# A change to a kernel

A Trainium2 kernel in raw Bass. Each change is traced through the code before it is run; then its result is given, and at the end why.

## The inputs

From the reference program:

~~~python
kernel_name = 'mk_flamingo_gated_d2_seqx_r4_1c288c'
~~~

The reference program's inputs, by name, type and shape:

~~~text
x: float32 [2, 512, 256]
ctx_768: float32 [2, 1024, 192]
mask_BxS2_bk0: bool [2, 1024]
g_xattn: float32 [2]
g_ffn: float32 [2]
L0_xattn_ln_x_g: float32 [192]
L0_xattn_ln_x_b: float32 [192]
L0_xattn_ln_l_g: float32 [256]
L0_xattn_ln_l_b: float32 [256]
L0_xattn_qn_g: float32 [64]
L0_xattn_kn_g: float32 [64]
L0_xattn_Wq: float32 [256, 256]
L0_xattn_Wkv: float32 [512, 192]
L0_xattn_Wlkv: float32 [512, 256]
L0_xattn_Wo: float32 [256, 256]
L0_xattn_bo: float32 [256]
L0_ffn_k0: bool [512, 1024]
L0_ffn_k1: bool [1024, 1024]
L0_ffn_k2: bool [1024, 256]
L0_ffn_s0: float32 []
L0_ffn_s1: float32 []
L0_ffn_s2: float32 []
L1_xattn_Wq: float32 [256, 1024]
L1_xattn_Wk: float32 [192, 1024]
L1_xattn_Wv: float32 [192, 1024]
L1_xattn_Wo: float32 [1024, 256]
L1_xattn_bo: float32 [256]
L1_ffn_gate_w: float32 [16, 256]
L1_ffn_gate_bias: float32 [16]
L1_ffn_w1: float32 [16, 192, 256]
L1_ffn_w2: float32 [16, 256, 192]
L1_ffn_w3: float32 [16, 192, 256]
L1_ffn_ws1: float32 [192, 256]
L1_ffn_ws2: float32 [256, 192]
L1_ffn_ws3: float32 [192, 256]
~~~

## The kernel

This version passes the check below. Parts that the changes do not touch are left out, as marked.

~~~python
from contextlib import ExitStack
import concourse.bass as bass
from concourse import mybir
from concourse.alu_op_type import AluOpType as ALU
F32 = mybir.dt.float32
F32R = mybir.dt.float32r
U8 = mybir.dt.uint8
U32 = mybir.dt.uint32
ACT = mybir.ActivationFunctionType
AX = mybir.AxisListType
P = 128
NB, S, D = 2, 512, 256
KT = D // P
TT = S // P
# ... lines 15 to 24 left out
FF = 1024
MT = FF // P
E, EI = 16, 192
ET = 26
LN_EPS = 1e-5
SCALE = DH ** -0.5
BIG = 3.0e38
NEXT_ORDER = [0, 2, 3, 1, 4, 5, 6, 7, 8, 9, 10, 11, 12, 13]
# ... lines 33 to 41 stand in the diff
W0 = {"q": 0, "lkv": 512, "kv": 1536, "wo": 2560}
W0_COLS = 3072
W1 = {"q": 0, "k": 512, "v": 1024, "wo": 1536}
W1_COLS = 2048
WE_COLS = 768
CHUNK = 1024
R_LN, R_W, R_XC = 0, 4096, 10240
# ... lines 49 to 51 left out
R_COLS = 40960
# ... lines 53 to 60 left out
def program(nc, stack, x_d, ctx_d, ctxT_d, mask_d, cst_d, bo_d, gbias_d, w0_d, k0_d, k1_d, k2_d, w1_d,
            gw_d, we_d, eye_d, ones_d, iota_d, out_d, comb_d):
    def sb(name, shape, dt=F32):
        return stack.enter_context(nc.sbuf_tensor(name, shape, dt))
    def sem(name):
        return stack.enter_context(nc.semaphore(name))
    R = sb("R", [P, R_COLS], F32R)
# ... lines 68 to 71 left out
    tg = sb("tg", [P, 8])
    bo = sb("bo", [P, D])
# ... lines 74 to 79 left out
    FA = sb("FA", [P, 4096])
    FB = sb("FB", [P, 2816])
    wst = sb("wst", [P, 2048])
# ... lines 83 to 86 left out
    LNH = R[:, R_LN:R_LN + 2048].rearrange("p (k n) -> p k n", k=KT)
    LNL = R[:, R_LN + 2048:R_LN + 4096].rearrange("p (k n) -> p k n", k=KT)
    XC0 = [R[:, R_XC + 2048 * j:R_XC + 2048 * (j + 1)].rearrange("p (k n) -> p k n", k=2) for j in range(2)]
    XC1 = [R[:, R_XC + 4096 * j:R_XC + 4096 * (j + 1)].rearrange("p (k n) -> p k n", k=2) for j in range(2)]
    zero = R[:, 9728:9728 + P]
    pair1_keys = [FA[:, 2560:3072], FA[:, 3584:4096]]
    WH = R[:, R_W:R_W + W0_COLS]
    WL = R[:, R_W + W0_COLS:R_W + 2 * W0_COLS]
# ... lines 95 to 102 left out
    PS = stack.enter_context(nc.psum_tensor("PS", [P, 8, 512], F32))
# ... lines 104 to 132 left out
    L0, L1 = Attention(0), Attention(1)
# ... lines 134 to 136 left out
    def key_low(eng, i, h):
        (rows, other), (p, cols) = halves[h], key_block(i)
        lo = L0.q_lo[rows, 2 * p + h, cols] if i < 2 else L0.k[other, 2 * p + h, cols]
        hi = (L0.q if i < 2 else L0.k)[rows, 2 * p + h, cols]
        return eng.tensor_tensor(lo, FA[rows, 512 * i:512 * i + 512], hi.bitcast(F32), ALU.subtract)
# ... lines 142 to 148 stand in the diff
    fw2 = R[:, 9216:9728].rearrange("p (r n) -> p r n", r=2)
    hf = FA[:, 0:1024].rearrange("p (r n) -> p r n", r=2)
    k0b = FA[:, 2560:3584].bitcast(U8).rearrange("p (k n) -> p k n", k=4)
    k12b = FB[:, 2048:2688].bitcast(U8).rearrange("p (r n) -> p r n", r=2)
    ew = [[R[:, R_W + 1536 * r + 768 * j:R_W + 1536 * r + 768 * (j + 1)] for j in range(2)] for r in range(2)]
# ... lines 154 to 162 left out
    comb_rows = [xs[0:E, :], FA[0:E, 3584:4096]]
    names = (
        "x_in0 x_in1 ctx_in mask_in cst_in bo_in w0_in0 w0_in1 w1_in k0_in k1_in0 k1_in1 ctxT_in0 ctxT_in1 gw_in we_in0 we_in1 comb_in0 comb_in1 "
        "comb_out stores zeroed gates bo_gated bo_added w0_split maskbias_ready "
        "ln_var ln_std ln_xn ln_turned ln_aff ln_hi ln_lo cx_var cx_std cx_xn cx_turned cx_aff cx_hi cx_lo "
# ... lines 168 to 174 stand in the diff
    def first(eng, name, value):
        if not isinstance(value, int) or value > 0:
            eng.wait_ge(s[name], value)
    class Steps:
        def __init__(self, eng, name):
            self.eng, self.sem, self.base, self.n = eng, s[name], 0, 0
# ... lines 181 to 183 left out
        def wait(self):
            self.eng.wait_ge(self.sem, self.base + self.n)
    mm = nc.tensor.matmul
    eye_ap = eye[:, :]
# ... lines 188 to 192 left out
    def group(out, passes, skip=False):
        for n, (a, b) in enumerate(passes):
            last = mm(out, a, b, start=(n == 0), stop=(n == len(passes) - 1), skip_group_check=skip)
        return last
# ... lines 197 to 199 left out
    def wpair(layer, name, kt, width, a, b, rows=P):
        lo, hi = wcol(layer, name, kt, width, a, b)
# ... lines 202 to 208 left out
    block = stack.enter_context(nc.Block())
    @block.sync
    def _(sp):
        sp.sem_inc(s["f3_done"], AHEAD_F3)
        sp.sem_inc(s["e_y"], AHEAD_Y)
        sp.sem_inc(s["g_done"], AHEAD_G)
        sp.dma_start(x[:, 0:TT, :], x_d[0].rearrange("(t p) n -> p t n", p=P)).then_inc(s["x_in0"], 16)
# ... lines 216 to 221 left out
        sp.dma_start(wst[:, 0:CHUNK], w0_d[:, 0:CHUNK]).then_inc(s["w0_in0"], 16)
        sp.dma_start(wst[:, CHUNK:2 * CHUNK], w0_d[:, CHUNK:2 * CHUNK]).then_inc(s["w0_in1"], 16)
        sp.dma_start(mask8, mask_d[0:1, :].partition_broadcast(P)).then_inc(s["mask_in"], 16)
        sp.dma_start(x[:, TT:2 * TT, :], x_d[1].rearrange("(t p) n -> p t n", p=P)).then_inc(s["x_in1"], 16)
        sp.dma_start(bo[:, :], bo_d[0:1, :].partition_broadcast(P)).then_inc(s["bo_in"], 16)
        sp.wait_ge(s["w0_split"], 1)
        sp.dma_start(wst[:, 0:CHUNK], w0_d[:, 2 * CHUNK:3 * CHUNK]).then_inc(s["w0_in0"], 16)
# ... lines 229 to 232 left out
        sp.wait_ge(s["bo_added"], NB)
        sp.dma_start(bo[:, :], bo_d[1:2, :].partition_broadcast(P)).then_inc(s["bo_in"], 16)
# ... lines 235 to 237 left out
        sp.wait_ge(s["ln_turned"], NB + 1)
        sp.dma_start(wst[:, 0:W1_COLS], w1_d[0]).then_inc(s["w1_in"], 16)
        sp.wait_ge(s["x_att"], 4)
        sp.wait_ge(s["maxed"], 2 * UNITS)
        def context_load(c):
            kt, h = c // 2, c % 2
            for to in ((0,) if kt == 0 else (0, DC1)):
# ... lines 245 to 262 stand in the diff
            sp.wait_ge(s["w1o_split"], g + 2)
            sp.dma_start(wst[:, 0:W1_COLS], w1_d[bass.ds(g + 2, 1)].rearrange("g p n -> (g p) n")).then_inc(s["w1_in"], 16)
        sp.wait_ge(s["w1o_split"], NG1)
        sp.dma_start(gst, gw_d).then_inc(s["gw_in"], 16)
# ... lines 267 to 292 left out
        for t in range(NB * TT):
            sp.wait_ge(s["out_ready"], t + 1)
            sp.dma_start(out_d[t // TT, (t % TT) * P:(t % TT) * P + P, :], x[:, t, :]).then_inc(s["stores"], 16)
        sp.wait_ge(s["stores"], 16 * NB * TT)
    @block.gpsimd
    def _(pool):
        step = Steps(pool, "pool_step")
        g = nc.gpsimd
        def split(hi, lo, src):
            step(g.tensor_scalar(hi, src, 1.0, 0.0, ALU.mult, ALU.add))
            step.wait()
            return g.tensor_tensor(lo, src, hi.bitcast(F32), ALU.subtract)
        def pair1_low(C, count):
            for n in range(2):
                pool.wait_ge(s["pj_hi"], count + n)
                for h, (rows, other) in enumerate(halves):
                    cols = slice(512 * n, 512 * n + 512)
                    g.tensor_tensor(L1.k[other, 2 + h, cols], pair1_keys[n][rows, :], L1.k[rows, 2 + h, cols].bitcast(F32),
                                    ALU.subtract).then_inc(s["k_lo"], 1)
                    pool.wait_ge(s["k_lo"], 4 * (C - 2) + 2 * n + h + 1)
        def stack_low(c, n):
            return g.tensor_scalar(WH[DC1:P, c:c + n], WL[DC1:P, c:c + n].bitcast(F32), 1.0, 0.0, ALU.mult, ALU.add)
        def copy_queries(L, C, count):
            name = "qk0_hi" if L.layer == 0 else "pj_hi"
            for slot in range(HG):
                if slot % 2 == 0:
                    pool.wait_ge(s[name], count[slot // 2])
                rows, other = halves[slot % 2]
                pool.sem_inc(s["pool_free"], 1)
                g.tensor_scalar(L.q[other, slot, :], L.q[rows, slot, :].bitcast(F32), 1.0, 0.0, ALU.mult,
                                ALU.add).then_inc(s["q_twice"], 1)
                pool.wait_ge(s["q_twice"], HG * C + slot + 1)
            pool.sem_inc(s["pool_free"], 1)
        def zero_spare_queries(L, count):
            for h, (rows, other) in enumerate(halves):
                spare = L.q_lo.rearrange("p (a h) n -> p h a n", h=2)[other, h]
                g.memset(spare.bitcast(F32), 0.0).then_inc(s["qlo_zeroed"], 1)
                pool.wait_ge(s["qlo_zeroed"], count + h + 1)
# ... lines 331 to 333 left out
        for c in range(W0_COLS // CHUNK):
# ... lines 335 to 337 left out
            if c == W0["kv"] // CHUNK + 1:
                step(last)
                step.wait()
# ... lines 341 to 344 left out
        for b in range(NB):
            pool.wait_ge(s["ln_xn"], 2 * b + 1)
            pool.wait_ge(s["bo_gated"], 1)
            for t in range(TT):
                last = g.tensor_tensor(x[:, b * TT + t, :], x[:, b * TT + t, :], bo[:, :], ALU.add)
            last.then_inc(s["bo_added"], 1)
            pool.wait_ge(s["cx_hi"], 4 * b + 4)
            pool.wait_ge(s["bo_added"], b + 1)
            g.tensor_scalar(XC0[0][DC1:P, 1, :], XC0[0][0:DC1, 1, :].bitcast(F32), 1.0, 0.0, ALU.mult,
                            ALU.add).then_inc(s["cx_twice"], 1)
            pool.wait_ge(s["cx_twice"], b + 1)
            copy_queries(L0, b, (8 * b + 2, 8 * b + 2))
            if b == 1:
                zero_spare_queries(L0, 2)
            for i in range(8):
                pool.wait_ge(s["qk0_hi"], 8 * b + i + 1)
                key_low(g, i, 1).then_inc(s["qk0_lo_pool"], 1)
                pool.wait_ge(s["qk0_lo_pool"], 8 * b + i + 1)
# ... lines 363 to 389 stand in the diff
            for t in range(TT):
# ... lines 391 to 401 stand in the diff
            pair1_low(2 * i + 1, 28 * i - 14 + 5)
            pool.wait_ge(s["w1_in"], 16 * i + 16)
            pool.wait_ge(s["pj_done"], 28 * i)
            n = W1["wo"]
            pool.sem_inc(s["pool_free"], 1)
            g.tensor_scalar(WH[:, 0:n], wst[:, 0:n], 1.0, 0.0, ALU.mult, ALU.add).then_inc(s["pool_step"], 1)
            pool.wait_ge(s["pool_step"], step.n + 3 * (i - 1) + 1)
            g.tensor_tensor(WL[:, 0:n], wst[:, 0:n], WH[:, 0:n].bitcast(F32), ALU.subtract).then_inc(s["pool_step"], 1)
            pool.wait_ge(s["pool_step"], step.n + 3 * (i - 1) + 2)
            pool.sem_inc(s["pool_free"], 1)
            stack_low(W1["k"] + 256, 256)
            stack_low(W1["v"] + 256, 256).then_inc(s["w1q_split"], 1)
            pool.wait_ge(s["w1q_split"], i + 1)
# ... lines 415 to 418 left out
            g.tensor_scalar(WH[:, n:W1_COLS], wst[:, n:W1_COLS], 1.0, 0.0, ALU.mult, ALU.add).then_inc(s["pool_step"], 1)
            pool.wait_ge(s["pool_step"], step.n + 3 * (i - 1) + 3)
            g.tensor_tensor(WL[:, n:W1_COLS], wst[:, n:W1_COLS], WH[:, n:W1_COLS].bitcast(F32),
                            ALU.subtract).then_inc(s["w1o_split"], 1)
            pool.wait_ge(s["w1o_split"], i + 1)
# ... lines 424 to 428 left out
        split(gw[0].rearrange("p k n -> p (k n)"), gw[1].rearrange("p k n -> p (k n)"), gst).then_inc(s["gw_split"], 1)
        pool.wait_ge(s["at_lo"], 4 + 4 * NG1)
        g.memset(comb, 1.0).then_inc(s["ones_set"], 1)
        base = step.n
        with pool.Fori(0, ET // 2) as i:
            for r in range(2):
# ... lines 435 to 439 left out
                g.tensor_scalar(ew[r][0][:, 0:512], est[:, r, 0:512], 1.0, 0.0, ALU.mult, ALU.add).then_inc(s["pool_step"], 1)
                pool.wait_ge(s["pool_step"], base + 4 * i + 2 * r + 1)
                g.tensor_tensor(ew[r][1][:, 0:512], est[:, r, 0:512], ew[r][0][:, 0:512].bitcast(F32),
                                ALU.subtract).then_inc(s["e_split_in"], 1)
                pool.wait_ge(s["e_y"], AHEAD_Y + 4 * i + 2 * r - 2)
                pool.sem_inc(s["pool_free"], 1)
                g.tensor_scalar(ew[r][0][:, 512:768], est[:, r, 512:768], 1.0, 0.0, ALU.mult, ALU.add).then_inc(s["pool_step"], 1)
# ... lines 447 to 450 left out
    def _(pe):
        def ln_turn(n, banks, tokens=xn):
            pe.wait_ge(s["ln_xn"], n)
            for kt in range(KT):
                for t in range(TT):
                    last = nc.tensor.transpose(PS[:, banks[kt], t * P:t * P + P], tokens[t][:, kt * P:kt * P + P], eye_ap)
            last.then_inc(s["ln_turned"], 1)
# ... lines 458 to 473 left out
        def attention(L, b, C, filler=None):
# ... lines 475 to 499 left out
            if L.layer == 0:
# ... lines 501 to 504 left out
                pe.wait_ge(s["qlo_zeroed"], 2 * b + 2)
# ... lines 506 to 512 left out
            for u in range(UNITS + 2):
# ... lines 514 to 519 left out
                if L.layer == 1 and u == 0:
                    pe.wait_ge(s["pj_lo"], 14 * (C - 1))
# ... lines 522 to 527 left out
                if L.layer == 0:
                    if u + 2 < UNITS:
                        scores(L, C, u + 2, 0)
                    elif filler:
                        filler(u)
# ... lines 533 to 540 stand in the diff
                    filler(u)
                if u + 2 < UNITS and L.layer == 0:
                    scores(L, C, u + 2, 1)
                    scores(L, C, u + 2, 2)
        def out_rows(L, C):
# ... lines 546 to 551 left out
        def out_project(L, b, C, parts=range(2), banks=(6, 7)):
            pe.wait_ge(s["at_lo"], 2 * C + 2)
            for w in parts:
                for e in range(2):
                    tt = 2 * w + e
# ... lines 557 to 573 left out
        for b in range(NB):
            pe.wait_ge(s["ln_lo"], 2 * b + 2)
# ... lines 576 to 587 left out
            for i in range(8):
                if i >= 4:
                    pe.wait_ge(s["qk0_sq"], 8 * b + i - 3)
                if i < 2:
                    passes = three([(wpair(0, "q", kt, 256, i * P, i * P + P), lat[kt]) for kt in range(KT)])
                else:
                    p, n = (i - 2) // 3, (i - 2) % 3
                    if n < 2:
                        passes = context_passes(0, "kv", 512, p * P, p * P + P, XC0, n * 512, n * 512 + 512, True)
                    else:
                        passes = three([(wpair(0, "lkv", kt, 512, p * P, p * P + P), lat[kt]) for kt in range(KT)])
# ... lines 599 to 602 left out
            def value_tile(t):
                if t >= 3:
                    pe.wait_ge(s["v0_lo"], 12 * b + t - 2)
                if t < CT:
                    passes = context_passes(0, "kv", 512, 256, 512, XC0, t * P, t * P + P, False)
                else:
                    c = (t - CT) * P
                    passes = three([((LNH0[:, kt, c:c + P], LNL0[:, kt, c:c + P]), wpair(0, "lkv", kt, 512, 256, 512))
                                    for kt in range(KT)])
                group(PS[:, 5 + t % 3, 0:256], passes).then_inc(s["v0_done"], 1)
# ... lines 613 to 637 left out
        pe.wait_ge(s["fw0_ready"], KT)
        for j in range(2 * MT):
# ... lines 640 to 642 left out
                ln_turn(2 * NB + 2, LN_BANKS[1])
            if m == 0:
                pe.wait_ge(s["ln_lo"], 2 * NB + 2 * (h + 1))
            if j >= 4:
                pe.wait_ge(s["f_act"], j - 3)
# ... lines 648 to 681 stand in the diff
                if freed[n]:
                    pe.wait_ge(s["pj_lo"], J0 + freed[n])
                out = PS[:, banks[n], :]
                if j < 2:
                    passes = three([(wpair(1, "q", kt, 256, j * P, j * P + P),
                                     (LNH[:, kt, b * S:b * S + S], LNL[:, kt, b * S:b * S + S])) for kt in range(KT)])
                elif j < 6:
                    p, c = (j - 2) // 2, NCTX * b + (j - 2) % 2 * 512
                    passes = context_passes(1, "k", 256, p * P, p * P + P, XC1, c, c + 512, True)
                else:
                    c = NCTX * b + (j - 6) * P
# ... lines 693 to 698 stand in the diff
                c = t * P
                passes = three([((LNH[:, kt, c:c + P], LNL[:, kt, c:c + P]), (gw[0][:, kt, :], gw[1][:, kt, :]))
                                for kt in range(KT)])
                last = group(PS[:, 3, t * E:t * E + E], passes)
            last.then_inc(s["gate_done"], 1)
        def block(C, b, wo=None, wq=None, late=True, more=True):
            J1 = 14 * (C - 1)
            def fill(u):
                if late and u in (3, 5):
                    w = u // 2 - 1
                    if w == 0 and wo is not None:
                        pe.wait_ge(s["w1o_split"], wo)
# ... lines 711 to 717 stand in the diff
                elif more and u == UNITS - 1:
                    project(1 - b, J1, range(1, 4))
            attention(L1, b, C, fill)
            if not more:
# ... lines 722 to 736 left out
            first_scores(C + 1, J1, 1)
        def first_scores(C, J1, u):
            if u == 0:
                pe.wait_ge(s["q_twice"], HG * C + HG // 2)
# ... lines 741 to 760 stand in the diff
            block(2 * i + 4, 0)
        block(2 * NG1 + 1, 1, wo=NG1, more=False)
        def zero_banks(w):
            return mm(PS[:, w, :], zero, LNH[:, 0, 0:512], start=True, stop=False, skip_group_check=True)
        def gate_up(j, tile, r, h):
# ... lines 766 to 768 left out
            for part in (1, 0):
# ... lines 770 to 773 left out
                group(PS[:, 2 * h + part, :], three(pairs)).then_inc(s["g_done" if part == 0 else "u_done"], 1)
        def down(j, tile, r, h):
# ... lines 776 to 778 left out
            for tt in range(TT):
                T = TT * h + tt
# ... lines 781 to 814 left out
        base = 2 * ET - 4
# ... lines 816 to 820 left out
    def _(act):
        a_ = nc.scalar.activation
        col = {n: cst[:, i:i + 1] for i, n in enumerate(CONST)}
        def ln_root(n, cols=TT):
            act.wait_ge(s["ln_var"], n)
            a_(rstd[:, 8:8 + cols], rstd[:, 0:cols], ACT.Sqrt).then_inc(s["ln_std"], 1)
        def ln_split(n, b, dst, banks=None):
            act.wait_ge(s["ln_turned"], n)
            for kt in range(KT):
                a_(dst[:, kt, b * S:b * S + S], PS[:, (banks or LN_BANKS[b])[kt], :], ACT.Copy).then_inc(s["ln_hi"], 1)
# ... lines 831 to 840 left out
        def attention(L, b, C, filler=None):
# ... lines 842 to 897 left out
        for b in range(NB):
# ... lines 899 to 911 left out
            a_(rr[:, 64:128], PS[:, 4, 0:64], ACT.Sqrt).then_inc(s["qk0_norm"], 1)
            def value_hi(t):
                act.wait_ge(s["v0_done"], 12 * b + t + 1)
                a_(L0.v[:, t, :, 0:DH], PS[:, 5 + t % 3, 0:256].rearrange("p (h c) -> p h c", h=HG),
                   ACT.Copy).then_inc(s["v0_hi"], 1)
            for t in range(3):
                value_hi(t)
            for i in range(8):
                value_hi(3 + i)
                act.wait_ge(s["qk0_scaled"], 8 * b + i + 1)
                p, cols = key_block(i)
# ... lines 923 to 939 left out
        for j in range(2 * MT):
            if j == 2:
                ln_root(2 * NB + 2)
            elif j == 6:
                ln_split(NB + 2, 1, LNH)
# ... lines 945 to 956 stand in the diff
                act.wait_ge(s["pj_done"], J0 + n + 1)
                src = PS[:, banks[n], :]
                if j < 6:
                    for h, (rows, other) in enumerate(halves):
                        if j < 2:
                            ins = a_(L1.q[rows, 2 * j + h, :], src[rows, :], ACT.Copy, scale=SCALE)
                        else:
                            p, c = (j - 2) // 2, (j - 2) % 2 * 512
                            ins = a_(L1.k[rows, 2 * p + h, c:c + 512], src[rows, :], ACT.Copy)
                else:
                    ins = a_(L1.v[:, j - 6, :, 0:DH], src[:, 0:256].rearrange("p (h c) -> p h c", h=HG), ACT.Copy)
                if j in (4, 5):
# ... lines 969 to 977 stand in the diff
                    ln_root(4 * NB + 1)
            attention(L1, b, C, fill)
            if not more:
                ln_split(3 * NB + 1, 0, LNH)
                out_hi(L1, b, C)
                return
            project_hi(C + 1, J1, range(4, 6))
            exp(L1, C + 1, 0)
# ... lines 986 to 1000 stand in the diff
        block(2 * NG1 + 1, 1, more=False)
        def job(j, c):
            act.wait_ge(s["g_done"], AHEAD_G + j + 1)
            a_(silu[:, c % 2, :], PS[:, 2 * (c % 2), :], ACT.Silu).then_inc(s["e_silu"], 1)
            act.wait_ge(s["e_full"], j + 1)
            act.wait_ge(s["e_y"], AHEAD_Y + j - 1)
            a_(eh[:, c % 2, 0, :], hful[:, c % 2, :], ACT.Copy).then_inc(s["e_hi"], 1)
# ... lines 1008 to 1011 left out
        a_(wst[:, 1728:1856], PS[:, 3, 0:P], ACT.Sigmoid).then_inc(s["gate_sig"], 1)
# ... lines 1013 to 1018 left out
    def _(dve):
        step = Steps(dve, "dve_step")
        v = nc.vector
        def inc(ins, name):
            ins.then_inc(s[name], 1)
        def statistics(src, tiles, means, var, inv):
# ... lines 1025 to 1027 left out
            step.wait()
# ... lines 1029 to 1031 left out
            step.wait()
            step(v.tensor_scalar(var, means[:, 0:tiles, 1], LN_EPS, None, ALU.add))
            step.wait()
            return v.reciprocal(inv, var)
        def norm_statistics(src):
            inc(statistics(src, TT, mv, rstd[:, 4:8], rstd[:, 0:TT]), "ln_var")
        def norm_apply(n, src, dst=xn):
            dve.wait_ge(s["ln_std"], n)
            for t in range(TT):
                last = v.tensor_scalar(dst[t], src(t), mv[:, t, 0:1], rstd[:, 8 + t:9 + t], ALU.subtract, ALU.mult)
            inc(last, "ln_xn")
        def norm(n, src, dst=xn):
            norm_statistics(src)
            norm_apply(n, src, dst)
# ... lines 1046 to 1054 left out
        def x_tiles(b):
            return lambda t: x[:, b * TT + t, :]
        def split_norm(n, b, banks=None):
            for kt in range(KT):
                dve.wait_ge(s["ln_hi"], 2 * (n - 1) + kt + 1)
                cols = slice(b * S, b * S + S)
                inc(v.tensor_tensor(LNL[:, kt, cols], PS[:, (banks or LN_BANKS[b])[kt], :], LNH[:, kt, cols].bitcast(F32), ALU.subtract), "ln_lo")
# ... lines 1062 to 1078 left out
        def attention(L, b, C, filler=None):
            U0, K0 = UNITS * C, BLOCKS * C
            G0 = L.ng * UNITS * C if L.layer == 0 else 32 * C + 32
            def split(u):
                for g_ in range(L.ng):
                    dve.wait_ge(s["p_hi"], G0 + L.ng * u + g_ + 1)
                    hi, lo = (L.pt[j][:, (u // 2) % 2, 4 * g_:4 * g_ + 4, (u % 2) * P:(u % 2) * P + P] for j in range(2))
                    turned = L.turn(u, g_).rearrange("p (t n) -> p t n", t=4)
                    inc(v.tensor_tensor(lo, turned, hi.bitcast(F32), ALU.subtract), "p_lo")
# ... lines 1088 to 1133 left out
        def out_add(L, b, C, parts=range(2), banks=(6, 7)):
# ... lines 1135 to 1152 left out
        def context_lo(b, i):
            gg, kt = i // 2, i % 2
            rows = P if kt == 0 else DC1
            cols = slice(gg * 512, gg * 512 + 512)
# ... lines 1157 to 1170 left out
        inc(v.tensor_scalar(bo[:, :], bo[:, :], tg[:, 0:1], None, ALU.mult), "bo_gated")
# ... lines 1172 to 1175 left out
        for b in range(NB):
# ... lines 1177 to 1223 left out
            dve.wait_ge(s["bo_added"], b + 1)
# ... lines 1225 to 1237 left out
            else:
                dve.wait_ge(s["k0_in"], 16)
                for kt in range(KT):
                    inc(v.tensor_tensor(fw0[:, kt, :], k0b[:, kt, :], k0b[:, KT + kt, :], ALU.subtract), "fw0_ready")
# ... lines 1242 to 1261 stand in the diff
                last = v.scalar_tensor_tensor(xt, PS[:, 4 + w, :], tg[:, gate:gate + 1], xt, ALU.mult, ALU.add)
                if name == "out_ready":
                    last.then_inc(s[name], 2)
            return last
        def project_lo(J0, jobs, order=NEXT_ORDER, banks=NEXT_BANKS):
            for n in jobs:
                j = order[n]
                dve.wait_ge(s["pj_hi"], J0 + n + 1)
                if j in (4, 5):
                    dve.wait_ge(s["pj_lo"], J0 + n)
                    dve.sem_inc(s["pj_lo"], 1)
                    continue
                src = PS[:, banks[n], :]
                if j < 6:
                    for h, (rows, other) in enumerate(halves):
                        if j < 2:
                            ins = v.scalar_tensor_tensor(L1.q_lo[rows, 2 * j + h, :], src[rows, :], SCALE,
                                                         L1.q[rows, 2 * j + h, :].bitcast(F32), ALU.mult, ALU.subtract)
                        else:
                            p, cols = (j - 2) // 2, slice((j - 2) % 2 * 512, (j - 2) % 2 * 512 + 512)
                            ins = v.tensor_tensor(L1.k[other, 2 * p + h, cols], src[rows, :],
                                                  L1.k[rows, 2 * p + h, cols].bitcast(F32), ALU.subtract)
                else:
# ... lines 1285 to 1293 stand in the diff
                    project_lo(J1, {UNITS: range(2), UNITS + 1: range(2, 4)}.get(u, ()))
                elif u == 7:
                    dve.wait_ge(s["x_att"], 2 * C)
                    norm_statistics(x_tiles(0))
                elif u == 10:
                    dve.wait_ge(s["k_lo"], 4 * (C - 1))
                    norm_apply(4 * NB + 1, x_tiles(0), late0)
            attention(L1, b, C, fill)
            if not more:
                split_norm(3 * NB + 1, 0)
                out_norm(L1, C)
                out_lo(L1, b, C)
                out_add(L1, b, C)
                return
            project_lo(J1, range(4, 6))
            maximum(L1, C + 1, 0)
            out_norm(L1, C)
# ... lines 1311 to 1337 stand in the diff
            block(2 * i + 4, 0)
        block(2 * NG1 + 1, 1, more=False)
        def job(j, c, comb_seen):
            r, h = c // 2, c % 2
# ... lines 1342 to 1353 left out
        dve.wait_ge(s["ln_turned"], 3 * NB + 1)
# ... lines 1355 to 1365 left out
        def do(ins):
            step(ins)
            step.wait()
# ... lines 1369 to 1437 left out
def kernel(**inputs):
# ... lines 1439 to 1442 left out
    def pack(*parts):
        out = []
        for w in parts:
            rows, cols = w.shape
# ... lines 1447 to 1496 left out
~~~

## The check

Each version is built for the chip and then run in the instruction-level simulator with its race detector on. The run must end, and the outputs must be finite and agree with the reference within bounds. A version can fail by a data race, a semaphore race, a deadlock, NaN or inf, wrong values, a read of memory that it has not written, or a refusal by the build. The simulator fills memory that was never written with NaN and refuses most reads of bytes that still belong to an earlier tile.

## Change 1, to the kernel above

~~~diff
--- before.py
+++ after.py
@@ -33,9 +33,11 @@
 NEXT_BANKS = [0, 1, 3, 4, 6, 3, 4, 6, 7, 3, 4, 6, 7, 2]
 NEXT_FREED = [0, 0, 0, 0, 0, 3, 4, 5, 0, 6, 7, 8, 9, 0]
 AHEAD_F3, AHEAD_Y, AHEAD_G = 2, 4, 4
-FIRST_ORDER = [2, 3, 6, 7, 4, 5, 8, 9, 10, 11, 12, 13, 0, 1]
-FIRST_BANKS = [0, 1, 2, 3, 0, 1, 2, 3, 0, 1, 2, 3, 2, 3]
-FIRST_FREED = [0, 0, 0, 0, 1, 2, 3, 4, 5, 6, 7, 8, 9, 10]
+FIRST_ORDER = [2, 3, 4, 5, 0, 1, 6, 7, 8, 9, 10, 11, 12, 13]
+FIRST_BANKS = [2, 3, 2, 3, 2, 3, 5, 2, 3, 5, 2, 5, 2, 5]
+FIRST_FREED = [0, 0, 1, 2, 0, 0, 0, 5, 6, 7, 8, 10, 11, 12]
+HIDDEN_TURN = (2, 3)
+CONTEXT_AT = {1: 0, 3: 2, 11: 1, 14: 3}
 SPARE_BANKS = (5, 7)
 CTX_BANKS = [3, 4, 2, 5]
 LN_BANKS = [(0, 1), (6, 7)]
@@ -142,7 +144,9 @@
     maskbias = FB[:, 0:NCTX]
     mask8 = FB[:, NK0:NK0 + 256].bitcast(U8)
     at32 = FB[:, 1792:2816].rearrange("p (j n) -> p j n", j=2)
-    h1 = [R[:, 18432 + 8192 * j:18432 + 8192 * (j + 1)].rearrange("p (k n) -> p k n", k=MT) for j in range(2)]
+    h1 = [[R[:, 18432 + 4096 * j:18432 + 4096 * (j + 1)].rearrange("p (k n) -> p k n", k=MT) for j in (2 * h, 2 * h + 1)]
+          for h in range(2)]
+    mid_rows = [FB[:, D * t:D * t + D] for t in range(TT)]
     fw0 = R[:, 34816:36864].rearrange("p (k n) -> p k n", k=KT)
     fw1 = R[:, 36864:38912].rearrange("p (r k n) -> p r k n", r=2, k=MT)
     fh2 = R[:, 38912:40960].rearrange("p (r j n) -> p r j n", r=2, j=2)
@@ -168,7 +172,7 @@
         "qk0_done qk0_raw qk0_sq qk0_ss qk0_norm qk0_rr qk0_spread qk0_rb qk0_scaled qk0_hi qk0_lo qk0_lo_pool v0_done v0_hi v0_lo "
         "scored_context scored maxed expd turned p_hi p_lo pv_done o_tmp o_sum rsum rspread rbc at_norm at_hi at_lo wo_done x_att "
         "q_twice k_lo cx_twice pj_done pj_hi pj_lo w1q_split w1o_split xc_lo "
-        "fw0_ready fw1_ready f1_done f2_done f_act f_hi f_lo f3_done x_ffn "
+        "fw0_ready fw1_ready f1_done f2_done f_act f_hi f_lo f3_done x_ffn ln_half "
         "ones_set gw_split gate_done gate_sig rt_comb rt_turned rt_copied e_split_in e_split_out g_done u_done e_comb e_silu e_full e_hi e_lo e_y "
         "out_ready qlo_zeroed xc_zeroed dve_step pool_step pool_free").split()
     s = {n: sem(n) for n in names}
@@ -245,18 +249,18 @@
                 rows = P if kt == 0 else DC1
                 sp.dma_start(FB[to:to + rows, 1024 * h:1024 * h + 1024],
                              ctxT_d[kt * P:kt * P + rows, h * 1024:h * 1024 + 1024]).then_inc(s[f"ctxT_in{h}"], 16)
-        def ffn_load(m):
-            sp.dma_start(k12b[:, m % 2, 0:FF], k1_d[m]).then_inc(s[f"k1_in{m % 2}"], 16)
-            sp.dma_start(k12b[:, m % 2, FF:FF + D], k2_d[m]).then_inc(s[f"k1_in{m % 2}"], 16)
+        def ffn_load(j):
+            sp.dma_start(k12b[:, j % 2, 0:FF], k1_d[j % MT]).then_inc(s[f"k1_in{j % 2}"], 16)
+            sp.dma_start(k12b[:, j % 2, FF:FF + D], k2_d[j % MT]).then_inc(s[f"k1_in{j % 2}"], 16)
         for c in range(2):
             context_load(c)
             ffn_load(c)
-        for c in range(2):
-            sp.wait_ge(s["xc_lo"], c + 1)
-            context_load(c + 2)
-        for m in range(2, MT):
-            sp.wait_ge(s["fw1_ready"], m - 1)
-            ffn_load(m)
+        for j in range(2, 2 * MT):
+            sp.wait_ge(s["fw1_ready"], j - 1)
+            ffn_load(j)
+            if j in (4, 14):
+                sp.wait_ge(s["xc_lo"], 1 if j == 4 else 3)
+                context_load(2 if j == 4 else 3)
         sp.wait_ge(s["w1o_split"], 1)
         sp.dma_start(wst[:, 0:W1_COLS], w1_d[1]).then_inc(s["w1_in"], 16)
         with sp.Fori(0, NG1 - 2) as g:
@@ -363,27 +367,6 @@
         pool.wait_ge(s["at_lo"], 4)
         pool.wait_ge(s["wo_done"], 4)
         g.memset(zero.bitcast(F32), 0.0).then_inc(s["zeroed"], 1)
-        for m in range(MT):
-            pool.wait_ge(s[f"k1_in{m % 2}"], 32 * (m // 2 + 1))
-            if m >= 2:
-                pool.wait_ge(s["f3_done"], AHEAD_F3 + 2 * m - 2)
-            step(g.tensor_scalar(fw1[:, m % 2].rearrange("p k n -> p (k n)"), k12b[:, m % 2, 0:FF], 2.0, -1.0, ALU.mult, ALU.add))
-            step.wait()
-            g.tensor_scalar(fw2[:, m % 2], k12b[:, m % 2, FF:FF + D], 2.0, -1.0, ALU.mult, ALU.add).then_inc(s["fw1_ready"], 1)
-            if m == 1:
-                for c in range(4):
-                    kt, h = c // 2, c % 2
-                    pool.wait_ge(s[f"ctxT_in{h}"], 16 if kt == 0 else 48)
-                    cols = slice(1024 * h, 1024 * h + 1024)
-                    split(XC1[0][:, kt, cols], XC1[1][:, kt, cols], FB[:, cols]).then_inc(s["xc_lo"], 1)
-                pool.wait_ge(s["w1_in"], 16)
-                n = W1["wo"]
-                step(split(WH[:, 0:n], WL[:, 0:n], wst[:, 0:n]))
-                step.wait()
-                stack_low(W1["k"] + 256, 256)
-                stack_low(W1["v"] + 256, 256).then_inc(s["w1q_split"], 1)
-                pool.wait_ge(s["w1q_split"], 1)
-                split(WH[:, n:W1_COLS], WL[:, n:W1_COLS], wst[:, n:W1_COLS]).then_inc(s["w1o_split"], 1)
         def add_bias(b):
             pool.wait_ge(s["ln_xn"], 2 * NB + NB + b + 1)
             pool.wait_ge(s["bo_gated"], 2)
@@ -391,11 +374,43 @@
                 last = g.tensor_tensor(x[:, b * TT + t, :], x[:, b * TT + t, :], bo[:, :], ALU.add)
             last.then_inc(s["bo_added"], 1)
             pool.wait_ge(s["bo_added"], NB + b + 1)
-        pool.wait_ge(s["f2_done"], 2 * MT)
-        zero_spare_queries(L1, 4)
-        add_bias(0)
-        pair1_low(2, 5)
-        copy_queries(L1, 2, (14, 14))
+        for j in range(2 * MT):
+            r, n = j % 2, 512 * (j - 5)
+            pool.wait_ge(s[f"k1_in{r}"], 32 * (j // 2 + 1))
+            if j >= 2:
+                pool.wait_ge(s["f3_done"], AHEAD_F3 + j - 1)
+            step(g.tensor_scalar(fw1[:, r].rearrange("p k n -> p (k n)"), k12b[:, r, 0:FF], 2.0, -1.0, ALU.mult, ALU.add))
+            step.wait()
+            g.tensor_scalar(fw2[:, r], k12b[:, r, FF:FF + D], 2.0, -1.0, ALU.mult, ALU.add).then_inc(s["fw1_ready"], 1)
+            if j in CONTEXT_AT:
+                kt, h = CONTEXT_AT[j] // 2, CONTEXT_AT[j] % 2
+                pool.wait_ge(s[f"ctxT_in{h}"], 16 if kt == 0 else 48)
+                for c in range(1024 * h, 1024 * h + 1024, 512):
+                    cols = slice(c, c + 512)
+                    last = split(XC1[0][:, kt, cols], XC1[1][:, kt, cols], FB[:, cols])
+                last.then_inc(s["xc_lo"], 1)
+            elif j in (5, 6, 7):
+                pool.wait_ge(s["w1_in"], 16)
+                step(split(WH[:, n:n + 512], WL[:, n:n + 512], wst[:, n:n + 512]))
+                step.wait()
+                if j == 7:
+                    stack_low(W1["k"] + 256, 256)
+                    stack_low(W1["v"] + 256, 256).then_inc(s["w1q_split"], 1)
+                    pool.wait_ge(s["w1q_split"], 1)
+            elif j == 9:
+                n = W1["wo"]
+                split(WH[:, n:W1_COLS], WL[:, n:W1_COLS], wst[:, n:W1_COLS]).then_inc(s["w1o_split"], 1)
+            elif j == 10:
+                pool.wait_ge(s["fw1_ready"], j + 1)
+                pool.wait_ge(s["f2_done"], MT)
+                zero_spare_queries(L1, 4)
+            elif j == 12:
+                add_bias(0)
+            elif j == 13:
+                pool.wait_ge(s["fw1_ready"], j + 1)
+                pair1_low(2, 3)
+        pool.wait_ge(s["fw1_ready"], 2 * MT)
+        copy_queries(L1, 2, (5, 6))
         add_bias(1)
         with pool.Fori(1, NG1) as i:
             copy_queries(L1, 2 * i + 1, (28 * i - 14 + 1, 28 * i - 14 + 4))
@@ -533,8 +548,6 @@
                 if u == 2:
                     if L.layer == 0:
                         first(pe, "x_att", 2 * C)
-                    else:
-                        pe.wait_ge(s["ln_lo"], 4 * NB + 4)
                 if u >= 2:
                     values(u // 2 - 1, u % 2)
                 if L.layer == 1 and filler:
@@ -648,34 +661,6 @@
             passes = [(fw0[:, kt, m * P:m * P + P], X[:, kt, h * 512:h * 512 + 512])
                       for kt in range(KT) for X in (LNH, LNL)]
             group(PS[:, j % 4, :], passes).then_inc(s["f1_done"], 1)
-        pe.wait_ge(s["zeroed"], 1)
-        for w in range(4):
-            last = mm(PS[:, 4 + w, :], zero, LNH[:, 0, 0:512], start=True, stop=False, skip_group_check=True)
-        pe.wait_ge(s["f_lo"], 2 * MT)
-        def ffn2(j, m, r, h):
-            if h == 0:
-                pe.wait_ge(s["fw1_ready"], m + 1)
-            pe.wait_ge(s["f_act"], 2 * MT + j - 3)
-            passes = [(fw1[:, r, kt, :], X[:, kt, h * 512:h * 512 + 512]) for kt in range(MT) for X in h1]
-            group(PS[:, (2 * r + h) % 4, :], passes).then_inc(s["f2_done"], 1)
-        def ffn3(j, r, h):
-            pe.wait_ge(s["f_lo"], 2 * MT + j + 1)
-            for tt in range(TT):
-                T = TT * h + tt
-                for part in range(2):
-                    last = mm(PS[:, 4 + T // 2, (T % 2) * D:(T % 2) * D + D], fh2[:, h, part, tt * P:tt * P + P],
-                              fw2[:, r, :], start=False, stop=False, skip_group_check=True)
-            last.then_inc(s["f3_done"], 1)
-        ffn2(0, 0, 0, 0)
-        with pe.Fori(0, MT // 2 - 1) as i:
-            for c in range(4):
-                ffn2(4 * i + c + 1, 2 * i + (c + 1) // 2, ((c + 1) // 2) % 2, (c + 1) % 2)
-                ffn3(4 * i + c, c // 2, c % 2)
-        base = 2 * MT - 4
-        for c in range(4):
-            if c < 3:
-                ffn2(base + c + 1, MT - 2 + (c + 1) // 2, (c + 1) // 2, (c + 1) % 2)
-            ffn3(base + c, c // 2, c % 2)
         def project(b, J0, jobs, order=NEXT_ORDER, banks=NEXT_BANKS, freed=NEXT_FREED):
             for n in jobs:
                 j = order[n]
@@ -693,6 +678,47 @@
                     passes = context_passes(1, "v", 256, 0, 256, XC1, c, c + P, False)
                     out = out[:, 0:256]
                 group(out, passes).then_inc(s["pj_done"], 1)
+        pe.wait_ge(s["zeroed"], 1)
+        for w in range(4):
+            last = mm(PS[:, 4 + w, :], zero, LNH[:, 0, 0:512], start=True, stop=False, skip_group_check=True)
+        def ffn2(j):
+            h, r = j // MT, j % 2
+            if j % MT == 0:
+                pe.wait_ge(s["f_lo"], MT * (h + 1))
+            pe.wait_ge(s["fw1_ready"], j + 1)
+            pe.wait_ge(s["f_act"], 2 * MT + j - (3 if j < 2 else 1))
+            passes = [(fw1[:, r, kt, :], X[:, kt, :]) for kt in range(MT) for X in h1[h]]
+            group(PS[:, r, :], passes).then_inc(s["f2_done"], 1)
+        def ffn3(j):
+            h, r = j // MT, j % 2
+            pe.wait_ge(s["f_lo"], 2 * MT + j + 1)
+            for tt in range(TT):
+                T = TT * h + tt
+                for part in range(2):
+                    last = mm(PS[:, 4 + T // 2, (T % 2) * D:(T % 2) * D + D], fh2[:, r, part, tt * P:tt * P + P],
+                              fw2[:, r, :], start=False, stop=False, skip_group_check=True)
+            last.then_inc(s["f3_done"], 1)
+        def first_project(jobs):
+            project(0, 0, jobs, FIRST_ORDER, FIRST_BANKS, FIRST_FREED)
+        ffn2(0)
+        for j in range(2 * MT):
+            if j + 1 < 2 * MT:
+                ffn2(j + 1)
+            ffn3(j)
+            if j == 8:
+                pe.wait_ge(s["w1q_split"], 1)
+                pe.wait_ge(s["xc_lo"], 2)
+                pe.wait_ge(s["f_act"], 2 * MT)
+            if 8 <= j < 12:
+                first_project(range(j - 8, j - 7))
+            elif j == 12:
+                pe.wait_ge(s["pj_lo"], 4)
+                ln_turn(3 * NB + 1, HIDDEN_TURN)
+            elif j == 14:
+                pe.wait_ge(s["ln_lo"], 4 * NB + 2)
+                first_project(range(4, 5))
+            elif j == 15:
+                first_project(range(5, 6))
         def router(b):
             pe.wait_ge(s["ln_lo"], 6 * NB + 2 * (b + 1))
             for t in range(TT * b, TT * b + TT):
@@ -711,7 +737,18 @@
                     if w == 1:
                         pe.wait_ge(s["x_att"], 2 * C - 1)
                     out_project(L1, 1 - b, C - 1, (w,), (5, 5))
+                if not late and u in (5, 7):
+                    kt = u // 2 - 2
+                    pe.wait_ge(s["ln_xn"], 3 * NB + 2)
+                    if kt == 1:
+                        pe.wait_ge(s["ln_lo"], 4 * NB + 3)
+                    for t in range(TT):
+                        last = nc.tensor.transpose(PS[:, 5, t * P:t * P + P], mid_rows[t][:, kt * P:kt * P + P], eye_ap)
+                    last.then_inc(s["ln_turned" if kt else "ln_half"], 1)
                 if more and u == UNITS - 2:
+                    if not late:
+                        pe.wait_ge(s["ln_lo"], 4 * NB + 4)
+                        pe.wait_ge(s["xc_lo"], 4)
                     if wq is not None:
                         pe.wait_ge(s["w1q_split"], wq)
                     project(1 - b, J1, range(1))
@@ -741,20 +778,15 @@
             pe.wait_ge(s["pj_lo"], J1 + (11 if u else 3))
             for n in range(L1.nb):
                 scores(L1, C, u, n)
-        pe.wait_ge(s["w1q_split"], 1)
-        pe.wait_ge(s["xc_lo"], 4)
+        pe.wait_ge(s["x_ffn"], 1)
+        first_project(range(6, 8))
+        pe.wait_ge(s["qlo_zeroed"], 6)
         pe.wait_ge(s["f_act"], 4 * MT)
-        project(0, 0, range(12), FIRST_ORDER, FIRST_BANKS, FIRST_FREED)
-        pe.wait_ge(s["pj_lo"], 10)
-        ln_turn(3 * NB + 1, LN_BANKS[0])
-        pe.wait_ge(s["ln_lo"], 4 * NB + 2)
-        project(0, 0, range(12, 14), FIRST_ORDER, FIRST_BANKS, FIRST_FREED)
-        pe.wait_ge(s["x_ffn"], NB)
-        pe.wait_ge(s["pj_lo"], 14)
-        pe.wait_ge(s["qlo_zeroed"], 6)
+        pe.wait_ge(s["pj_lo"], 5)
         first_scores(NB, 0, 0)
+        first_project(range(8, 14))
         first_scores(NB, 0, 1)
-        ln_turn(3 * NB + 2, SPARE_BANKS)
+        pe.wait_ge(s["x_ffn"], 2)
         block(2, 0, late=False)
         with pe.Fori(0, NG1 - 1) as i:
             block(2 * i + 3, 1, wo=i + 1, wq=i + 2)
@@ -945,12 +977,9 @@
             act.wait_ge(s["f1_done"], j + 1)
             if j >= 2:
                 act.wait_ge(s["f_lo"], j - 1)
+            h, m = j // MT, j % MT
+            a_(h1[h][0][:, m, :], PS[:, j % 4, :], ACT.Relu, scale=tg[:, 4:5]).then_inc(s["f_hi"], 1)
             a_(hf[:, j % 2, :], PS[:, j % 4, :], ACT.Relu, scale=tg[:, 4:5]).then_inc(s["f_act"], 1)
-        with act.Fori(0, MT // 2) as i:
-            for c in range(4):
-                act.wait_ge(s["f2_done"], 4 * i + c + 1)
-                act.wait_ge(s["f_lo"], 2 * MT + 4 * i + c - 1)
-                a_(hf[:, c % 2, :], PS[:, c, :], ACT.Relu, scale=tg[:, 5:6]).then_inc(s["f_act"], 1)
         def project_hi(C, J0, jobs, order=NEXT_ORDER, banks=NEXT_BANKS):
             for n in jobs:
                 j = order[n]
@@ -969,9 +998,30 @@
                     first(act, "k_lo", 4 * (C - 2))
                     ins = a_(pair1_keys[j - 4], src, ACT.Copy)
                 ins.then_inc(s["pj_hi"], 1)
-        def block(C, b, more=True):
+        def first_hi(jobs):
+            project_hi(NB, 0, jobs, FIRST_ORDER, FIRST_BANKS)
+        for j in range(2 * MT):
+            act.wait_ge(s["f2_done"], j + 1)
+            act.wait_ge(s["f3_done"], AHEAD_F3 + j - 1)
+            a_(fh2[:, j % 2, 0, :], PS[:, j % 2, :], ACT.Relu, scale=tg[:, 5:6]).then_inc(s["f_hi"], 1)
+            act.wait_ge(s["f_lo"], 2 * MT + j - 1)
+            a_(hf[:, j % 2, :], PS[:, j % 2, :], ACT.Relu, scale=tg[:, 5:6]).then_inc(s["f_act"], 1)
+            if 9 <= j < 13:
+                first_hi(range(j - 9, j - 8))
+            if j == 10:
+                ln_root(3 * NB + 1)
+            elif j == 13:
+                ln_split(2 * NB + 1, 0, LNH, HIDDEN_TURN)
+        def block(C, b, late=True, more=True):
             J1 = 14 * (C - 1)
             def fill(u):
+                if not late:
+                    if u == 3:
+                        ln_root(3 * NB + 2)
+                    elif u in (6, 8):
+                        kt = u // 2 - 3
+                        act.wait_ge(s["ln_turned" if kt else "ln_half"], 2 * NB + 2 if kt else 1)
+                        a_(LNH[:, kt, S:2 * S], PS[:, 5, :], ACT.Copy).then_inc(s["ln_hi"], 1)
                 if more:
                     project_hi(C + 1, J1, {UNITS - 2: range(1), UNITS: range(1, 2), UNITS + 1: range(2, 4)}.get(u, ()))
                 elif u == 8:
@@ -986,15 +1036,10 @@
             project_hi(C + 1, J1, range(6, 9))
             out_hi(L1, b, C)
             project_hi(C + 1, J1, range(9, 14))
-        project_hi(NB, 0, range(1), FIRST_ORDER, FIRST_BANKS)
-        ln_root(3 * NB + 1)
-        project_hi(NB, 0, range(1, 12), FIRST_ORDER, FIRST_BANKS)
-        ln_split(2 * NB + 1, 0, LNH)
-        project_hi(NB, 0, range(12, 14), FIRST_ORDER, FIRST_BANKS)
-        ln_root(3 * NB + 2)
+        first_hi(range(4, 10))
         exp(L1, NB, 0)
-        ln_split(2 * NB + 2, 1, LNH, SPARE_BANKS)
-        block(2, 0)
+        first_hi(range(10, 14))
+        block(2, 0, late=False)
         with act.Fori(0, NG1 - 1) as i:
             block(2 * i + 3, 1)
             block(2 * i + 4, 0)
@@ -1242,20 +1287,15 @@
             out_add(L0, b, b)
         dve.wait_ge(s["x_att"], 4)
         norm(2 * NB + 2, x_tiles(1))
-        def ffn_split(j, r, hi, lo):
+        def ffn_low(j, r, hi, lo):
             dve.wait_ge(s["f_act"], j + 1)
-            inc(v.tensor_copy(hi, hf[:, r, :]), "f_hi")
-            dve.wait_ge(s["f_hi"], j + 1)
             inc(v.tensor_tensor(lo, hf[:, r, :], hi.bitcast(F32), ALU.subtract), "f_lo")
         for j in range(2 * MT):
             h, m = j // MT, j % MT
             if j == 6:
                 split_norm(NB + 2, 1)
-            ffn_split(j, j % 2, h1[0][:, m, h * 512:h * 512 + 512], h1[1][:, m, h * 512:h * 512 + 512])
-        with dve.Fori(0, MT // 2) as i:
-            for c in range(4):
-                dve.wait_ge(s["f3_done"], AHEAD_F3 + 4 * i + c - 1)
-                ffn_split(2 * MT + 4 * i + c, c % 2, fh2[:, c % 2, 0, :], fh2[:, c % 2, 1, :])
+            dve.wait_ge(s["f_hi"], j + 1)
+            ffn_low(j, j % 2, h1[h][0][:, m, :], h1[h][1][:, m, :])
         def x_update(gate, name, banks=range(4)):
             for w in banks:
                 xt = x[:, 2 * w:2 * w + 2, :].rearrange("p t n -> p (t n)")
@@ -1285,9 +1325,49 @@
                     ins = v.tensor_tensor(L1.v[:, j - 6, :, DH:P], src[:, 0:256].rearrange("p (h c) -> p h c", h=HG),
                                           L1.v[:, j - 6, :, 0:DH].bitcast(F32), ALU.subtract)
                 inc(ins, "pj_lo")
+        def ffn_out(b):
+            dve.wait_ge(s["f3_done"], AHEAD_F3 + MT * (b + 1))
+            inc(x_update(6, "x_ffn", range(2 * b, 2 * b + 2)), "x_ffn")
+        def first_lo(jobs):
+            project_lo(0, jobs, FIRST_ORDER, FIRST_BANKS)
+        dve.wait_ge(s["bo_in"], 32)
+        inc(v.tensor_scalar(bo[:, :], bo[:, :], tg[:, 1:2], None, ALU.mult), "bo_gated")
+        for j in range(2 * MT):
+            dve.wait_ge(s["f3_done"], AHEAD_F3 + j - 1)
+            dve.wait_ge(s["f_hi"], 2 * MT + j + 1)
+            ffn_low(2 * MT + j, j % 2, fh2[:, j % 2, 0, :], fh2[:, j % 2, 1, :])
+            if j == 8:
+                ffn_out(0)
+            elif j == 9:
+                dve.wait_ge(s["x_ffn"], 1)
+                norm_statistics(x_tiles(0))
+            elif j == 10:
+                dve.wait_ge(s["ln_turned"], 2 * NB)
+                norm_apply(3 * NB + 1, x_tiles(0))
+                first_lo(range(1))
+            elif j == 11:
+                first_lo(range(1, 2))
+            elif j == 12:
+                first_lo(range(2, 4))
+            elif j == 13:
+                split_norm(2 * NB + 1, 0, HIDDEN_TURN)
         def block(C, b, late=True, more=True):
             J1 = 14 * (C - 1)
             def fill(u):
+                if not late:
+                    if u == 2:
+                        dve.wait_ge(s["x_ffn"], 2)
+                        norm_statistics(x_tiles(1))
+                    elif u == 4:
+                        dve.wait_ge(s["xc_lo"], 4)
+                        norm_apply(3 * NB + 2, x_tiles(1), mid_rows)
+                    elif u in (6, 8):
+                        kt = u // 2 - 3
+                        dve.wait_ge(s["ln_hi"], 4 * NB + 3 + kt)
+                        inc(v.tensor_tensor(LNL[:, kt, S:2 * S], PS[:, 5, :], LNH[:, kt, S:2 * S].bitcast(F32), ALU.subtract),
+                            "ln_lo")
+                if late and u == 4:
+                    dve.wait_ge(s["bo_added"], 2 * NB)
                 if late and u in (4, 6):
                     out_add(L1, 1 - b, C - 1, (u // 2 - 2,), (5, 5))
                 if more:
@@ -1311,27 +1391,11 @@
             project_lo(J1, range(6, 9))
             out_lo(L1, b, C)
             project_lo(J1, range(9, 14))
-        dve.wait_ge(s["bo_in"], 32)
-        inc(v.tensor_scalar(bo[:, :], bo[:, :], tg[:, 1:2], None, ALU.mult), "bo_gated")
-        def ffn_out(b):
-            dve.wait_ge(s["f3_done"], AHEAD_F3 + 2 * MT - 1 + b)
-            inc(x_update(6, "x_ffn", range(2 * b, 2 * b + 2)), "x_ffn")
-        ffn_out(0)
-        dve.wait_ge(s["x_ffn"], 1)
-        dve.wait_ge(s["ln_turned"], 2 * NB)
-        norm(3 * NB + 1, x_tiles(0))
-        project_lo(0, range(4), FIRST_ORDER, FIRST_BANKS)
+        first_lo(range(4, 5))
         ffn_out(1)
-        project_lo(0, range(4, 12), FIRST_ORDER, FIRST_BANKS)
-        split_norm(2 * NB + 1, 0)
-        project_lo(0, range(12, 14), FIRST_ORDER, FIRST_BANKS)
-        dve.wait_ge(s["x_ffn"], 2)
-        norm_statistics(x_tiles(1))
-        dve.wait_ge(s["ln_turned"], 2 * NB + 1)
-        norm_apply(3 * NB + 2, x_tiles(1))
+        first_lo(range(5, 8))
         maximum(L1, NB, 0)
-        split_norm(2 * NB + 2, 1, SPARE_BANKS)
-        dve.wait_ge(s["bo_added"], 2 * NB)
+        first_lo(range(8, 14))
         block(2, 0, late=False)
         with dve.Fori(0, NG1 - 1) as i:
             block(2 * i + 3, 1)
~~~

### Trace

1. Hunks in order.
- Constants: new `FIRST_ORDER`, `FIRST_BANKS`, `FIRST_FREED`, `HIDDEN_TURN` (banks 2, 3), `CONTEXT_AT`.
- Views: `h1[h][part]` becomes four blocks of 4096 columns from R 18432. `mid_rows` = FB 0:1024. New semaphore `ln_half`.
- SP: `ffn_load` runs 16 times; context loads 2 and 3 move to j = 4 and 14.
- Pool: one 16-trip loop holds weight unpacking, context splits, W1 splits, `zero_spare_queries`, `add_bias(0)`, `pair1_low`.
- PE: the `ln_lo` wait at u == 2 goes. `ffn2` uses bank j % 2, batch-major, with projections interleaved. Transposes into bank 5 inside `fill`.
- ACT: writes the hi parts (`f_hi`), early `first_hi`, bank 5 copies.
- DVE: `ffn_low` only; `ffn_out(0)`, the norm and `first_lo` are interleaved.

2. Context counts. `CONTEXT_AT` gives j=1: c=0 (kt 0, h 0), j=3: c=2 (kt 1, h 0), j=11: c=1 (kt 0, h 1), j=14: c=3 (kt 1, h 1). `xc_lo` 1..4 follows that order. SP's `context_load(2)` overwrites FB 0:1024 after `xc_lo` ≥ 1, and `context_load(3)` overwrites FB 1024:2048 after `xc_lo` ≥ 3. Both match. Pool waits 16 for kt 0 and 48 for kt 1 (16 + 2×16). At j=11 the wait for 16 on `ctxT_in1` precedes `xc_lo` 3, so the later loads cannot meet it.

3. Deadlock at j = 14? SP needs `fw1_ready` ≥ 13 (pool j=12) and `xc_lo` 3 (j=11) before `context_load(3)`; pool j=14 consumes it. SP j=15 needs `fw1_ready` 14 from pool j=13. No cycle. Batch 0 projections use XC1 columns 0:1024 (h 0), so `xc_lo` ≥ 2 suffices; batch 1 waits for 4.

4. `k1_in`: pool waits 32·(j//2+1). SP reloads slot j%2 after `fw1_ready` ≥ j−1, the increment of trip j−2, which read that slot. Consistent.

5. fw1/fw2 reuse. Pool trip j waits `f3_done` ≥ 2+j−1 = j+1, which is `ffn3(j−2)` done. `ffn2(j−2)` precedes it, and the Trainium skill (PSUM) states that matmuls complete in program order. PE issues `ffn3(j−2)` before `ffn2(j)`, which needs pool trip j, so the chain advances.

6. `ffn2` banks. j=0: `f_act` ≥ 13 (first-phase j=12, bank 0); j=1: ≥ 14 (j=13, bank 1). j=2: ≥ 17, second-phase trip 0, bank 0. j=15: ≥ 30, trip 13, bank 1. The added `f_hi` read precedes the `f_act` read on ACT. Banks 2 and 3 are first written after `f_act` ≥ 16.

7. h1 and fh2. h1[0] spans 18432:26624, h1[1] 26624:34816, 8×512 each. `ffn2(0)` waits `f_lo` ≥ 8, `ffn2(8)` ≥ 16. First-phase ACT writes `h1` after `f_lo` ≥ j−1; the same region was written earlier by DVE after `f_act`, so the prior owner is gated through `f1_done` alike. fh2 hi is rewritten after `f3_done` ≥ j+1. `ffn_low` waits on both `f_hi` and `f_act`.

8. Do L1 q/k/v overlap h1 while it is live? XC1 ends at 18432, so L1 buffers probably lie above it; the `Attention` layout is left out. The first L1 key write (ACT j=9, n=0) follows `f2_done` ≥ 10, past all h1[0] readers. Query writes (n=4, 5) come after `ffn2(15)`. `zero_spare_queries(L1, 4)` now waits `f2_done` ≥ 8, so it is safe against h1[0] but not against h1[1]. Values are written after the loop. Where k and q_lo sit cannot be read; the printed lines show no conflict.

9. Projection banks. Order: n0..3 keys (banks 2,3,2,3), n4, n5 queries (2,3), n6..13 values (5,2,3,5,2,5,2,5). n2 waits `pj_lo` 1, n3 waits 2. For j in (4,5) DVE raises `pj_lo` after `pj_hi`, so ACT's copy is finished. `ln_turn` into 2, 3 waits `pj_lo` 4. n4, n5 wait `ln_lo` ≥ 10, the two `split_norm(5,0)` increments (8 before). n7 frees n4 (5), n8 n5 (6), n9 n6 (7), n10 n7 (8), n11 n9 (10), n12 n10 (11), n13 n11 (12). All match. n6 on bank 5 waits `x_ffn` ≥ 1, after `ffn_out(0)` read banks 4, 5.

10. Accumulator bits. Banks 4–7 are zeroed with `start=True`; the interleaved groups start only banks 0–3 until `ffn3(15)`. Batch 0 uses T 0..3, banks 4, 5, complete at `f3_done` = 2+8 = 10. DVE reads 4, 5 while PE writes 6, 7: different banks.

11. Cycle check at j 8–13. PE n0 follows `ffn3(8)`; ACT j=9 copies it; DVE j=10 lowers it. PE n2 (after `ffn3(10)`) needs `pj_lo` 1 from DVE j=10, which needs `ln_std` 7 from ACT j=10, which needs `ln_var` 7 from DVE j=9. All are reachable. DVE j=12 `first_lo(2,4)` needs `pj_hi` 4 from ACT j=12. Pool j=12 `add_bias(0)` needs `ln_xn` 7. Pool j=13 `pair1_low(2,3)` waits `pj_hi` 3, 4. ACT j=13 `ln_split(5)` needs `ln_turn` at PE j=12, which precedes `ffn2(14)`. No cycle.

12. Aliases in FA and FB. `pair1_keys[0]` is FA 2560:3072, on `k0b`, consumed by `fw0_ready` long before. `xn` is rewritten at DVE j=10 after `ln_turned` ≥ 4; its location is left out. LNH batch 0 columns are overwritten at ACT j=13; the `zero` matmuls reading LNH finished before `f3_done`. `mid_rows` is written after `xc_lo` ≥ 4. `at32` (FB 1792:2816) overlaps context h 1 and `k12b`; `f3_done` 18 covers both, since `ffn2(15)` waits for `fw1_ready` ≥ 16, which Pool raises after the j = 14 split.

13. First scores. `copy_queries(L1,2,(5,6))` matches n4, n5. `first_scores(…,0)` waits `pj_lo` 3 by formula for `NEXT_ORDER`; here unit 0 needs q_lo of n4, supplied by the added `pj_lo` ≥ 5. `f_act` ≥ 32 frees banks 0, 1. The score banks and the `k_lo` wait are left out. DVE `maximum` after `first_lo(5,8)` and ACT `exp` after `first_hi(4,10)`: n10 needs `pj_lo` 8, and n11 needs 10, which follows `maximum`, already fed by issued scores. Banks 6, 7 are gated by `x_ffn` ≥ 2 before `block`.

14. Bank 5 in `fill`. n13 is lowered before DVE's block, and `ln_xn` ≥ 8 follows it. u=5: transposes, `ln_half`; ACT u=6 copies (`ln_hi` 11); DVE waits 11, gives `ln_lo` 11; PE u=7 waits 11; `ln_turned` reaches 6; ACT waits 6; `ln_hi` 12, `ln_lo` 12. The removed `ln_lo` ≥ 12 wait returns before `project(1−b)`. LNH columns S:2S are disjoint from batch 0 reads. `add_bias(1)` needs `ln_xn` 8, and the `bo_added` wait moved to late u=4, ahead of `out_add`.

15. Pool neighbours. Successive splits are chained through `step.wait()`. `xc_lo` rides on the second half's last op only; the second split's `step.wait()` follows the first subtract in the queue. ACT writing F32R by Relu resembles the Copy writes into F32R views elsewhere; the builder's rule is not printed.

16. Forecast. Every printed count, bank and free value matches, and no cycle appears. The riskiest new access is the early L1 key and spare-query write during live h1[1], ordered against h1[0] by `pool.wait_ge(s["f2_done"], MT)` and ACT's `f2_done` wait. A race from the unseen layout remains possible; a pass is expected.

Verdict before the run: it passes the check (chance of passing: 66 in 100).

### Result

The version passed the check. It also gave the right result on a Trainium2 chip.

## Why change 1 passed

A near version failed with a data race:

~~~text
RaceCondition: Serialization hazard (Pool instruction with Q7 core 4 writing SBUF partitions 64-79 then Pool instruction with Q7 core 0 writing SBUF partitions 64-79): the earlier instruction is Pool instruction #92 and engine Pool is only synchronized with Pool instructions through #91 when the current instruction issues; two Q7 cores both reading, or both writing, the same 16 SBUF partitions at the same time can corrupt data and hang the Pool engine (seen on trn2 hardware). Make the Pool engine wait for the earlier instruction's completion before it issues the current one.
Earlier instruction:
[cut]
~~~

From that version to this one:

~~~diff
--- before.py
+++ after.py
@@ -402,4 +402,5 @@
                 split(WH[:, n:W1_COLS], WL[:, n:W1_COLS], wst[:, n:W1_COLS]).then_inc(s["w1o_split"], 1)
             elif j == 10:
+                pool.wait_ge(s["fw1_ready"], j + 1)
                 pool.wait_ge(s["f2_done"], MT)
                 zero_spare_queries(L1, 4)
@@ -407,5 +408,7 @@
                 add_bias(0)
             elif j == 13:
+                pool.wait_ge(s["fw1_ready"], j + 1)
                 pair1_low(2, 3)
+        pool.wait_ge(s["fw1_ready"], 2 * MT)
         copy_queries(L1, 2, (5, 6))
         add_bias(1)
~~~

The weakest place was the new GpSimd loop. Each trip ends its weight unpacking with `g.tensor_scalar(fw2[:, r], ...).then_inc(s["fw1_ready"], 1)`, a write over all 128 partitions. The change put half-partition instructions directly behind it: `zero_spare_queries(L1, 4)` at j == 10, `pair1_low(2, 3)` at j == 13, and `copy_queries(L1, 2, (5, 6))` after trip 15.

The deciding rule is in the message: two Q7 cores must not write the same 16 partitions at once, whatever the bytes. Cores count from the operand's start partition. In the full write, core 4 serves partitions 64-79. In an operand starting at 64, core 0 serves them. The Trainium skill (GPSIMD Engine Reference) states that consecutive Pool instructions are no barrier between cores.

The near version lacked the three `fw1_ready` waits, with values 11, 14 and 16, each the count raised by the `fw2` write just issued. Its message fits: synchronized through #91 by `step.wait()`, with #92 still open. The pair is likely the `fw2` write of trip 10 and the first memset, which writes `other` for h == 0; the pair and `halves` are not printed. The neighbouring waits at j == 10 (`f2_done` ≥ 8) and j == 13 (`pj_hi` ≥ 3) come from other engines and imply only `fw1_ready` ≥ 8 and ≥ 12, so they do not cover that write. The `pj_hi` ≥ 5 wait in `copy_queries` does reach the write of trip 15 through PE and ACT, since projection n4 follows `ffn2(15)`, which waits for `fw1_ready` ≥ 16. Removing only one of the three waits: not run.

The trace in hindsight. The forecast was right, but no step reached the deciding risk. Step 15 looked at GpSimd neighbours for the splits only and passed over the three `fw1_ready` waits; step 16 named the h1[1] overlap as the riskiest access. The counts in steps 2 to 6, 9, 11 and 14 recount correctly and excluded deadlock and bank reuse. Step 7's claim on the prior owner of `h1`, step 8 (L1 layout), step 12 (`xn`) and step 13 (score banks, `k_lo` wait) rested on left-out lines. The result settles those doubts and step 15's doubt on Relu writing F32R: the build accepted it, the detector found no race, and the chip gave right values.

To carry over. When a change places a GpSimd instruction whose output starts at partition 64 directly behind a GpSimd write over all 128 partitions, check that a wait or an explicit drain on the engine covers that write's completion, even if the two touch different bytes.
